# A change to a kernel

A Trainium2 kernel in Tile. Each change is traced through the code before it is run; then its result is given, and at the end why.

## The inputs

The reference program's inputs, by name, type and shape:

~~~text
x: float32 [4, 8, 512, 512]
L0_conv_Wq: float32 [512, 512]
L0_conv_bnq_g: float32 [512]
L0_conv_bnq_b: float32 [512]
L0_conv_bnq_m: float32 [512]
L0_conv_bnq_v: float32 [512]
L0_conv_Wk: float32 [512, 512]
L0_conv_bnk_g: float32 [512]
L0_conv_bnk_b: float32 [512]
L0_conv_bnk_m: float32 [512]
L0_conv_bnk_v: float32 [512]
L0_conv_Wv: float32 [512, 512]
L0_conv_bnv_g: float32 [512]
L0_conv_bnv_b: float32 [512]
L0_conv_bnv_m: float32 [512]
L0_conv_bnv_v: float32 [512]
L0_conv_Wp: float32 [512, 512]
L0_conv_bnp_g: float32 [512]
L0_conv_bnp_b: float32 [512]
L0_conv_bnp_m: float32 [512]
L0_conv_bnp_v: float32 [512]
L0_conv_bias_table: float32 [1023, 8]
L0_conv_gate_scale: float32 [512]
L0_conv_gate_shift: float32 [512]
L1_conv_w: float32 [8, 1, 13, 13]
L2_conv_weight: float32 [8, 8, 3, 3]
L2_conv_bias: float32 [8]
L3_conv_weight: float32 [8, 8, 3, 3]
L3_conv_bias: float32 [8]
~~~

## The kernel

This version passes the check below.

~~~python
import math
from contextlib import ExitStack
import numpy as np
import concourse.bass as bass
import concourse.tile as tile
from concourse import bass_isa, mybir
from concourse._compat import with_exitstack
from concourse.masks import make_identity
F32 = mybir.dt.float32
BF16 = mybir.dt.bfloat16
F16 = mybir.dt.float16
F32R = mybir.dt.float32r
AF = mybir.ActivationFunctionType
ALU = mybir.AluOpType
AX = mybir.AxisListType
PSUM = bass.MemoryType.PSUM
P = 128
T, B, N, D, H = 4, 8, 512, 512, 8
DH = D // H
NC = N // P
G = 4
PAIR = B // G
EPS = 1e-5
MAX_Q = 127.0
ROUND = 12582912.0
K1, R1 = 13, 6
PH, NV = 4, D // 4
W1_IN, W1_OUT = 28, 16
W1_N = N // W1_OUT
X1_R, X1_U = N + 2 * R1, (D + 2 * R1) // PH
SHIFTS = 4
K1_P, M1 = W1_IN * PH, W1_OUT * PH
N_PS1 = 4
W2_ROWS = 16
W_IN, W_STEP, W_ALL = 8, 6, 85
N_PAIRS = (W_ALL + 3) // 4
W2_N = 2 * N_PAIRS - 1
HALF = P // 2
RING = 24
def place(q):
    p, c = divmod(q, 4)
    return p, c // 2, (c % 2) ^ (c // 2)
def windows(k):
    p, j = divmod(k, 2)
    every = [(a, 4 * p + 2 * j + (a ^ j)) for a in range(2)]
    return [(a, q) for a, q in every if q < W_ALL]
def valid(q):
    return 0 if q == 0 else 1, W_IN if q == W_ALL - 1 else W_IN - 1
BN = [f"L0_conv_bn{n}_{s}" for n in "qkvp" for s in "gbmv"]
COLS = BN + ["L0_conv_gate_scale", "L0_conv_gate_shift"]
def shape_constants():
    p = np.arange(P)
    block = (p[:, None] // DH == p[None, :] // DH).astype(np.float32)
    mask2 = np.zeros((2, W_IN, B, W2_N, 2), np.float32)
    for k in range(W2_N):
        for a, q in windows(k):
            mask2[a, slice(*valid(q)), :, k] = 1
    group = p % B // PAIR
    ind = (group[:, None] == np.arange(G)).astype(np.float32)
    same = (group[:, None] == group[None, :]).astype(np.float32)
    slide = np.zeros((K1, PH, W1_IN + W1_OUT - 1, PH), np.float32)
    for d in range(K1):
        slide[d, np.arange(PH), W1_OUT - 1 + d, np.arange(PH)] = 1
    eye = np.zeros((P // PH, PH, SHIFTS, W1_OUT, PH), np.float32)
    for o in range(W1_OUT):
        for f in range(PH):
            eye[o + R1, (f + R1) % PH, (f + R1) // PH, o, f] = 1
    c128 = np.concatenate(
        [block, same, ind, mask2.reshape(P, -1), eye.reshape(P, -1)], 1
    )
    c24 = np.zeros((3, B, 2 * W_IN + 1, B), np.float32)
    for dy in range(3):
        c24[dy, np.arange(B), W_IN - 1 + dy, np.arange(B)] = 1
    return c128, slide.reshape(K1, -1), c24.reshape(3 * B, -1)
@with_exitstack
def network(ctx: ExitStack, tc: tile.TileContext, i: dict, out: bass.AP):
    nc = tc.nc
    x_in = i["x"]
    x1d = [[tc.dram_tile([X1_R, PH * X1_U], F32, name=f"x1_{t}_{b}") for b in range(B)] for t in range(T)]
    x2d = [tc.dram_tile([N * B, D], F32, name=f"x2_{t}") for t in range(T)]
    const = ctx.enter_context(tc.tile_pool(name="const", bufs=1))
    small = ctx.enter_context(tc.tile_pool(name="small", bufs=2))
    n_c = i["c128"].shape[1] - SHIFTS * M1
    c128 = const.tile([P, n_c], F32, name="c128")
    nc.gpsimd.dma_start(c128, i["c128"][:, :n_c])
    at = 0
    def part(n):
        nonlocal at
        at += n
        return c128[:, at - n : at]
    block, same, ind = part(P), part(P), part(G)
    mask2 = part(W2_N * 2)
    ident = const.tile([P, P], F32, name="ident")
    make_identity(nc, ident)
    n_half = PAIR * N * 2
    avg = const.tile([P, P], F32, name="avg")
    nc.vector.memset(avg, 1.0 / n_half)
    avg_quarter = const.tile([P, P], F32, name="avg_quarter")
    nc.vector.memset(avg_quarter, 0.5 / n_half)
    avg_same = const.tile([P, P], F32, name="avg_same")
    nc.vector.tensor_scalar_mul(avg_same, same, 1.0 / n_half)
    neg_half = const.tile([P, 4 * G], F32, name="neg_half")
    nc.vector.memset(neg_half, -0.5)
    def group_stats(stats, n_groups, n, mask, weights, psum, name, n_each=D // 2, bufs=2):
        mean, m2 = stats[:, :, :, 1], stats[:, :, :, 2]
        gs = [P, n_groups]
        buf = small.tile([P, n_groups, n], F32, tag="gbuf", name=f"gbuf_{name}")
        part_sum = small.tile(gs, F32, tag="gsum", name=f"gsum_{name}")
        m = small.tile(gs, F32, tag=f"gmean_{bufs}", name=f"gmean_{name}", bufs=bufs)
        r = small.tile(gs, F32, tag=f"grstd_{bufs}", name=f"grstd_{name}", bufs=bufs)
        masks = mask.unsqueeze(1).to_broadcast([P, n_groups, n]) if mask is not None else None
        def over_partitions(src):
            nc.vector.tensor_reduce(part_sum, src, AX.X, ALU.add)
            ps = psum.tile(gs, F32, tag="misc", name=f"gps_{name}")
            nc.tensor.matmul(ps, lhsT=weights, rhs=part_sum, start=True, stop=True)
            return ps
        if mask is None:
            nc.vector.tensor_copy(m, over_partitions(mean))
        else:
            nc.vector.tensor_mul(buf, mean, masks)
            nc.vector.tensor_copy(m, over_partitions(buf))
        nc.vector.tensor_sub(buf, mean, m.unsqueeze(2).to_broadcast([P, n_groups, n]))
        nc.vector.tensor_mul(buf, buf, buf)
        nc.vector.scalar_tensor_tensor(
            buf, m2, 1.0 / n_each, buf, op0=ALU.mult, op1=ALU.add
        )
        if mask is not None:
            nc.vector.tensor_mul(buf, buf, masks)
        nc.vector.tensor_scalar_add(r, over_partitions(buf), EPS)
        nc.gpsimd.tensor_tensor(r, r, neg_half[:, :n_groups], op=ALU.pow)
        return m, r
    r1 = const.tile([P, G, T], F32, name="r1")
    mr1 = const.tile([P, G, T], F32, name="mr1")
    st1 = [const.tile([P, T, PAIR, NC, 2, 6], F32, name=f"st1_{g}") for g in range(G)]
    band1d = tc.dram_tile([K1_P, B * SHIFTS * M1], F32, name="band1d")
    def norm1(g, psum):
        m, r = group_stats(
            st1[g].rearrange("p t b c k (h z) -> p t (b c k h) z", z=3), T, PAIR * NC * 4, None,
            avg_quarter, psum, f"x1_{g}", n_each=D // 4,
        )
        nc.vector.tensor_copy(r1[:, g, :], r)
        nc.vector.tensor_mul(mr1[:, g, :], m, r)
    with ExitStack() as s:
        layer0(s, tc, i, x_in, x1d, ident, block, avg, group_stats, st1, norm1, band1d)
    def pool(name, bufs=1, **where):
        return tc.tile_pool(name=name, bufs=bufs, reuse_waits="tile", **where)
    late = ctx.enter_context(pool("late", side="right"))
    st2 = late.tile([P, T, B, W1_N // 2 // N_PS1, 6], F32, name="st2")
    m2 = late.tile([P, T, G], F32, name="m2")
    r2 = late.tile([P, T, G], F32, name="r2")
    most = late.tile([P, G], F32, name="most")
    early = {
        "x": ctx.enter_context(pool("x2", 6, side="right")),
        "u": ctx.enter_context(pool("u2", 4, side="right")),
        "y": ctx.enter_context(pool("y2", 2, side="right")),
        "o": ctx.enter_context(pool("o3", 6, side="right")),
    }
    with ExitStack() as s:
        ps_1 = s.enter_context(pool("ps_2", space=PSUM))
        layer1 = Layer1(s, tc, i, x1d, x2d, avg, group_stats, r1, mr1, st2, m2, r2, most, band1d, ps_1, pool)
        layer1.group(0)
        for g in range(1, G):
            if g == 1:
                norm1(G - 1, ps_1)
                w23 = weights23(tc, i, late, early["y"], ps_1, ident)
            layer1.group(g)
        layer1.next_norm(G - 1)
    with ExitStack() as s:
        layers23(
            s, tc, x2d, out, ident, ind, mask2, avg_same, group_stats, m2, r2, most, w23, early, pool
        )
def layer0(s, tc, i, x_in, x1d, ident, block, avg, group_stats, st1, norm1, band1d):
    nc = tc.nc
    half_scale = 0.5 / math.sqrt(D)
    ps_mm = s.enter_context(tc.tile_pool(name="ps_mm", bufs=2, space=PSUM))
    ps_b = s.enter_context(tc.tile_pool(name="ps_b", bufs=2, space=PSUM))
    ps_1 = s.enter_context(tc.tile_pool(name="ps_1", bufs=1, space=PSUM))
    wpool = s.enter_context(tc.tile_pool(name="w0", bufs=1))
    wT = {n: wpool.tile([P, NC, D], F32, name=f"w_{n}") for n in "vkq"}
    c_twice = {n: wpool.tile([P, D], F32, name=f"c2_{n}") for n in "vkp"}
    toep = [wpool.tile([P, H, NC * P + N - P], BF16, name=f"toep_{j}") for j in range(3)]
    wpT = [wpool.tile([P, NC, D], F32R, name=f"wp_{j}") for j in range(2)]
    cols = wpool.tile([P, len(COLS), NC], F32, name="cols")
    a_half = wpool.tile([P, 4, NC], F32, name="a_half")
    c_half = wpool.tile([P, 4, NC], F32, name="c_half")
    xp = s.enter_context(tc.tile_pool(name="x0", bufs=10))
    small0 = s.enter_context(tc.tile_pool(name="s0", bufs=4))
    x1p = s.enter_context(tc.tile_pool(name="x1p", bufs=2))
    state = s.enter_context(tc.tile_pool(name="state", bufs=1))
    work = s.enter_context(tc.tile_pool(name="work", bufs=1))
    def load_weights(n):
        nc.scalar.dma_start(wT[n], i[f"wT_{n}"].rearrange("(c p) e -> p c e", p=P))
    nc.scalar.dma_start(cols.rearrange("p a b -> p (a b)"), i["cols"])
    bn = cols[:, :16, :].rearrange("p (n s) c -> p n s c", s=4)
    ones = wpool.tile([P, P], F32, name="ones")
    nc.vector.memset(ones, 1.0)
    def batch_norms():
        neg_half = wpool.tile([P, 4, NC], F32, name="nh0")
        nc.vector.memset(neg_half, -0.5)
        nc.vector.tensor_scalar_add(a_half, bn[:, :, 3, :], EPS)
        nc.gpsimd.tensor_tensor(a_half, a_half, neg_half, op=ALU.pow)
        nc.vector.tensor_mul(a_half, a_half, bn[:, :, 0, :])
        nc.vector.tensor_scalar_mul(a_half, a_half, 0.5)
        c = c_half[:, :3, :]
        nc.vector.scalar_tensor_tensor(
            c, bn[:, :3, 2, :], -1.0, a_half[:, :3, :], op0=ALU.mult, op1=ALU.mult
        )
        nc.vector.scalar_tensor_tensor(
            c, bn[:, :3, 1, :], 0.5, c, op0=ALU.mult, op1=ALU.add
        )
    def along_free(cols):
        ps = ps_mm.tile([P, D], F32, tag="mm", name="ps_free")
        for c in range(NC):
            diag = work.tile([P, P], F32, tag="diag", name="diag", bufs=2)
            nc.vector.tensor_scalar_mul(diag, ident, cols[:, c : c + 1])
            nc.tensor.matmul(
                ps[:, c * P : (c + 1) * P], lhsT=ones, rhs=diag, start=True, stop=True
            )
        return ps
    def phases(x):
        return x.rearrange("p (v g) -> p g v", g=PH)
    def prepare_in(n):
        j = "qkvp".index(n)
        scale = along_free(a_half[:, j, :])
        for k in range(NC):
            nc.vector.tensor_mul(wT[n][:, k, :], wT[n][:, k, :], scale)
        return nc.scalar.mul(c_twice[n], along_free(c_half[:, j, :]), 2.0).ins
    def prepare_bias():
        n_u = toep[0].shape[2]
        table = i["table"]
        hankel = state.tile([P, 2, n_u], F32, tag="h_o", name="hankel")
        rest = state.tile([P, 2, n_u], F32, tag="h_p", name="rest")
        for h in range(H):
            src, r = hankel[:, h % 2, :], rest[:, h % 2, :]
            nc.scalar.dma_start(
                src, bass.AP(table.tensor, h * (2 * N - 1), [[1, P], [1, n_u]])
            )
            dst = [w[:, h, :] for w in toep]
            nc.scalar.copy(dst[0], src[:, ::-1])
            nc.vector.tensor_sub(r, src[:, ::-1], dst[0])
            nc.scalar.copy(dst[1], r)
            nc.vector.tensor_sub(r, r, dst[1])
            nc.scalar.copy(dst[2], r)
    def load_out():
        wp32 = work.tile([P, NC, D], F32, tag="so", name="wp32")
        nc.scalar.dma_start(wp32, i["wT_p"].rearrange("(c p) e -> p c e", p=P))
        return wp32
    def prepare_out(wp32):
        gate_scale, gate_shift = cols[:, 16, :], cols[:, 17, :]
        shift = ps_1.tile([P, NC], F32, tag="misc", name="shift")
        for e in range(NC):
            for k in range(NC):
                nc.tensor.matmul(
                    shift[:, e : e + 1],
                    lhsT=wp32[:, k, e * P : (e + 1) * P],
                    rhs=gate_shift[:, k : k + 1],
                    start=k == 0,
                    stop=k == NC - 1,
                )
        c = c_half[:, 3, :]
        nc.vector.tensor_sub(c, shift, bn[:, 3, 2, :])
        nc.vector.tensor_mul(c, c, a_half[:, 3, :])
        nc.vector.scalar_tensor_tensor(c, bn[:, 3, 1, :], 0.5, c, op0=ALU.mult, op1=ALU.add)
        nc.scalar.mul(
            c_twice["p"].rearrange("p (g v) -> p g v", g=PH), phases(along_free(c)), 2.0
        )
        scale = work.tile([P, D], F32, tag="v", name="scale_p", bufs=3)
        nc.scalar.copy(scale, along_free(a_half[:, 3, :]))
        for k in range(NC):
            wp = work.tile([P, D], F32, tag="v", name="wp_k", bufs=3)
            nc.vector.scalar_tensor_tensor(
                wp.rearrange("p (g v) -> p g v", g=PH), phases(wp32[:, k, :]),
                gate_scale[:, k : k + 1], phases(scale), op0=ALU.mult, op1=ALU.mult,
            )
            nc.scalar.copy(wpT[0][:, k, :], wp)
            nc.vector.tensor_sub(wp, wp, wpT[0][:, k, :].bitcast(F32))
            nc.scalar.copy(wpT[1][:, k, :], wp)
    def load_x(b, t, name):
        got = []
        for c in range(NC):
            xt = xp.tile([P, D], F32, tag="x", name=f"{name}_{b}_{t}_{c}")
            nc.sync.dma_start(xt, x_in[t, b, c * P : (c + 1) * P, :])
            got.append(xt)
        return got
    def count(xt, stats, pair):
        for c in range(NC):
            nc.vector.bn_stats(stats[:, pair, c, :], xt[c])
    def norm_of(g, t, stats):
        return group_stats(
            stats.rearrange("p b c (h z) -> p (b c h) z", z=3).unsqueeze(1), 1, PAIR * NC * 2,
            None, avg, ps_1, f"x0_{g}_{t}", bufs=2 * T + 1,
        )
    def new_stats(g, t):
        return small0.tile([P, PAIR, NC, 6], F32, tag="st0", name=f"st0_{g}_{t}")
    def fire(v, h, t, c_col, spikes):
        nc.vector.tensor_scalar(spikes, v, 1.0, None, op0=ALU.is_ge)
        if t < T - 1:
            nc.vector.scalar_tensor_tensor(v, v, 1.0, v, op0=ALU.is_lt, op1=ALU.mult)
            if c_col is None:
                nc.scalar.mul(h, v, 0.5)
            else:
                nc.scalar.activation(h, v, AF.Identity, bias=c_col, scale=0.5)
    def neuron_q(ps, c, t, spikes):
        a_col, c_col = a_half[:, 0, c : c + 1], c_half[:, 0, c : c + 1]
        h = h_of["q"][:, c, :]
        v = work.tile([P, N], F32, tag="v", name="v_q", bufs=3)
        if t == 0:
            nc.vector.tensor_scalar(v, ps, a_col, c_col, op0=ALU.mult, op1=ALU.add)
        else:
            nc.vector.scalar_tensor_tensor(v, ps, a_col, h, op0=ALU.mult, op1=ALU.add)
        fire(v, h, t, c_col, spikes)
    def potential(ps, n, c, t):
        before = c_twice[n] if t == 0 else h_of[n][:, c, :]
        v = work.tile([P, D], F32, tag="v", name=f"v_{n}", bufs=3)
        op = nc.vector.scalar_tensor_tensor(v, before, 0.5, ps, op0=ALU.mult, op1=ALU.add)
        potentials.append(op.ins)
        return v
    def keep(v, n, c, t):
        if t < T - 1:
            h = h_of[n][:, c, :]
            nc.vector.scalar_tensor_tensor(h, v, 1.0, v, op0=ALU.is_lt, op1=ALU.mult)
            nc.gpsimd.tensor_add(h, h, c_twice[n])
    def transposed(xt, k, m, r):
        ps = ps_1.tile([P, N], F32, tag="xT", name="ps_xT", bufs=2)
        for c in range(NC):
            nc.tensor.transpose(
                ps[:, c * P : (c + 1) * P], xt[c][:, k * P : (k + 1) * P], ident
            )
        xk = work.tile([P, N], F32, tag="xn", name="xn", bufs=6)
        nc.vector.tensor_scalar(xk, ps, m, r, op0=ALU.subtract, op1=ALU.mult)
        return xk
    def new_spikes():
        return {
            "q": work.tile([P, NC, N], F16, tag="q", name="q"),
            "k": work.tile([P, NC, D], BF16, tag="k", name="k"),
            "v": work.tile([P, NC, D], BF16, tag="vtok", name="vtok"),
        }
    def project_in(n, c, xn, got, t):
        ps = ps_mm.tile([P, D], F32, tag="mm", name="ps_in")
        cut = slice(c * P, (c + 1) * P)
        for k in range(NC):
            lhsT, rhs = (wT["q"][:, k, cut], xn[k]) if n == "q" else (xn[k][:, cut], wT[n][:, k, :])
            mm = nc.tensor.matmul(ps, lhsT=lhsT, rhs=rhs, start=k == 0, stop=k == NC - 1)
        if n == "q":
            neuron_q(ps, c, t, got["q"][:, c, :])
        else:
            v = potential(ps, n, c, t)
            nc.vector.tensor_scalar(got[n][:, c, :], v, 1.0, None, op0=ALU.is_ge)
            keep(v, n, c, t)
        return mm.ins
    def attend(got, t):
        q, k, v = got["q"], got["k"], got["v"]
        kv = ps_1.tile([P, NC, P], F32, tag="misc", name="ps_kv")
        for j in range(NC):
            cut = slice(j * P, (j + 1) * P)
            for c in range(NC):
                nc.tensor.matmul(
                    kv[:, j, :], lhsT=k[:, c, cut], rhs=v[:, c, cut],
                    start=c == 0, stop=c == NC - 1,
                )
        kvb = work.tile([P, NC, P], F16, tag="kvb", name="kvb")
        nc.vector.tensor_mul(kvb, kv, block.unsqueeze(1).to_broadcast([P, NC, P]))
        spikes = work.tile([P, NC, N], F32R, tag="so", name="so")
        for j in range(NC):
            pa = ps_1.tile([P, N], F32, tag="pa", name="ps_a")
            pb = ps_b.tile([P, N], F32, tag="pb", name="ps_b")
            for two in range(2):
                out = slice(two * DH, (two + 1) * DH)
                nc.tensor.matmul(
                    pa[out, :], lhsT=kvb[:, j, out], rhs=q[:, j, :], start=True, stop=True
                )
            for c in range(NC):
                u = P * (NC - 1 - c)
                for z in range(3):
                    for two in range(2):
                        h = 2 * j + two
                        nc.tensor.matmul(
                            pb[two * DH : (two + 1) * DH, :],
                            lhsT=v[:, c, h * DH : (h + 1) * DH],
                            rhs=toep[z][:, h, u : u + N],
                            start=c == 0 and z == 0,
                            stop=c == NC - 1 and z == 2,
                        )
            h = h_of["o"][:, j, :]
            w = work.tile([P, N], F32, tag="v", name="v_o", bufs=3)
            if t == 0:
                nc.scalar.mul(w, pa, half_scale)
            else:
                nc.vector.scalar_tensor_tensor(
                    w, pa, half_scale, h, op0=ALU.mult, op1=ALU.add
                )
            nc.vector.scalar_tensor_tensor(w, pb, 0.5, w, op0=ALU.mult, op1=ALU.add)
            fire(w, h, t, None, spikes[:, j, :])
        return spikes
    def project_out(so, c, xt, b, t):
        dst = x1d[t][b]
        last = D + 2 * R1 - 1
        ps = ps_mm.tile([P, D], F32, tag="mm", name="ps_out")
        for k in range(NC):
            for z in range(2):
                nc.tensor.matmul(
                    ps, lhsT=so[:, k, c * P : (c + 1) * P], rhs=wpT[z][:, k, :],
                    start=k == 0 and z == 0, stop=k == NC - 1 and z == 1,
                )
        v = potential(ps, "p", c, t)
        x1 = x1p.tile([P, PH, X1_U], F32, tag="x1", name=f"x1s_{b}_{t}_{c}")
        by_phase = xt.rearrange("p (v g) -> p g v", g=PH)
        for z in range(2):
            f, u = (2 * z + R1) % PH, (2 * z + R1) // PH
            own = x1[:, f : f + 2, u : u + NV]
            two = slice(2 * z, 2 * z + 2)
            nc.vector.scalar_tensor_tensor(
                own, v.rearrange("p (g v) -> p g v", g=PH)[:, two, :], 1.0,
                by_phase[:, two, :], op0=ALU.is_ge, op1=ALU.add,
            )
            nc.vector.bn_stats(st1[b // PAIR][:, t, b % PAIR, c, z, :], own)
        keep(v, "p", c, t)
        for f in range(PH):
            right = D + R1 + (f - R1 - D) % PH
            for first, end, mirror in ((f, R1, 2 * R1), (right, last + 1, 2 * (last - R1))):
                n = len(range(first, end, PH))
                u, fm, um = first // PH, (mirror - first) % PH, (mirror - first) // PH
                nc.gpsimd.tensor_copy(
                    x1[:, f, u : u + n], x1[:, fm, um - n + 1 : um + 1][:, ::-1]
                )
        flat = x1.rearrange("p f u -> p (f u)")
        at = R1 + c * P
        nc.gpsimd.dma_start(dst[at : at + P, :], flat)
        for n in range(R1):
            if c == 0:
                nc.scalar.dma_start(dst[n : n + 1, :], flat[R1 - n : R1 - n + 1, :])
            if c == NC - 1:
                row = P - 1 - R1 + n
                nc.scalar.dma_start(dst[X1_R - 1 - n : X1_R - n, :], flat[row : row + 1, :])
    steps = [(b, t) for b in range(B) for t in range(T)]
    last = len(steps) - 1
    norms, xs, xns = {}, {}, {}
    potentials = []
    def statistics(g, t, pair, xt):
        key = g, t
        if pair == 0:
            norms[key] = new_stats(g, t)
        count(xt, norms[key], pair)
        if pair == PAIR - 1:
            norms[key] = norm_of(g, t, norms[key])
    def transpose(n, k):
        if n <= last:
            b, t = steps[n]
            xns.setdefault(n, []).append(transposed(xs[n], k, *norms[b // PAIR, t]))
            if k == NC - 1:
                del xs[n]
    def load(n):
        if n <= last:
            xs[n] = load_x(*steps[n], "x")
    load(0)
    bands1(tc, i, band1d, ps_mm, work, state)
    load_weights("v")
    statistics(0, 0, 0, xs[0])
    statistics(0, 0, 1, load_x(1, 0, "xs"))
    batch_norms()
    load_weights("k")
    load_weights("q")
    for k in range(NC):
        transpose(0, k)
    prepare_in("v")
    first = [prepare_in("k")]
    h_of = {n: state.tile([P, NC, N], F32, tag=f"h_{n}", name=f"h_{n}") for n in "vkq"}
    for n in range(-1, last + 1):
        b, t = steps[max(n, 0)]
        if n >= 0:
            with tc.issue_after(did) if n == 0 else ExitStack():
                so = attend(spikes, t)
            residual = load_x(b, t, "xr")
        if n + 1 <= last:
            spikes = new_spikes()
            g, j = divmod(n + 1, PAIR * T)
            if n >= 0:
                load(n + 2)
            if j == 2 and g > 0:
                norm1(g - 1, ps_1)
            if g == 0 and n >= 0 and n + 2 < T:
                statistics(0, n + 2, 0, xs[n + 2])
                statistics(0, n + 2, 1, load_x(1, n + 2, "xs"))
            if g + 1 < G:
                t_next, pair = divmod(j, PAIR)
                statistics(
                    g + 1, t_next, pair, load_x((g + 1) * PAIR + pair, t_next, "xs")
                )
        for a, name in enumerate("vkq"):
            for c in range(NC):
                if n + 1 <= last:
                    did = project_in(name, c, xns[n + 1], spikes, steps[n + 1][1])
                if (n, name, c) == (-1, "v", 0):
                    first += [did, potentials[0]]
                    with ExitStack() as behind:
                        for op in first:
                            behind.enter_context(tc.issue_after(op))
                        load(1)
                        statistics(0, 1, 0, xs[1])
                        statistics(0, 1, 1, load_x(1, 1, "xs"))
                if n >= 0 and a < 2 and c % 2:
                    project_out(so, 2 * a + c // 2, residual[2 * a + c // 2], b, t)
                if a == 2 and c % 2:
                    transpose(n + 2, c // 2)
        if n + 1 <= last:
            del xns[n + 1]
        for k in range(2, NC):
            transpose(n + 2, k)
        if n < 0:
            with ExitStack() as behind:
                for op in first:
                    behind.enter_context(tc.issue_after(op))
                prepare_bias()
                prepare_out(load_out())
            for name in "op":
                h_of[name] = state.tile([P, NC, N], F32, tag=f"h_{name}", name=f"h_{name}")
def bands1(tc, i, band1d, psum, work, state):
    nc = tc.nc
    n_w, n_c = K1 + 2 * (PH - 1), i["c13"].shape[1]
    both = work.tile([K1, n_c + B * n_w], F32, tag="q", name="c13")
    c13 = both[:, :n_c]
    nc.scalar.dma_start(c13, i["c13"])
    w1 = both[:, n_c:].rearrange("k (c d) -> k c d", c=B)
    nc.vector.memset(w1, 0.0)
    taps = w1[:, :, PH - 1 : PH - 1 + K1]
    nc.scalar.dma_start(taps, i["w1"].rearrange("k (c d) -> k c d", c=B))
    band = state.tile([K1_P, B, SHIFTS, M1], F32, tag="h_q", name="band1")
    n_r = 4
    n_s = SHIFTS * PH
    c13 = c13.rearrange("k (f j) -> k f j", f=PH)
    for r0 in range(0, W1_OUT, n_r):
        ps = psum.tile([K1_P, n_r, B, n_s], F32, tag="mm", name="ps_band")
        for r in range(r0, r0 + n_r):
            at = (W1_OUT - 1 - r) * PH
            for f in range(PH):
                nc.tensor.matmul(
                    ps[:, r - r0, :, :].rearrange("p c z -> p (c z)"),
                    lhsT=c13[:, f, at : at + K1_P],
                    rhs=w1[:, :, f : f + n_s],
                    start=f == 0,
                    stop=f == PH - 1,
                )
        for z in range(SHIFTS):
            copy = nc.vector.tensor_copy if z % 2 else nc.scalar.copy
            copy(
                band[:, :, z, r0 * PH : (r0 + n_r) * PH].rearrange("p c (r o) -> p c r o", o=PH),
                ps[:, :, :, z * PH : (z + 1) * PH].rearrange("p r c o -> p c r o")[:, :, :, ::-1],
            )
    nc.scalar.dma_start(band1d, band.rearrange("p c s m -> p (c s m)"))
class Layer1:
    def __init__(
        self, s, tc, i, x1d, x2d, avg, group_stats, r1, mr1, st2, m2, r2, most, band1d, ps_1, pool
    ):
        nc = tc.nc
        self.__dict__.update(
            nc=nc, x1d=x1d, x2d=x2d, avg=avg, group_stats=group_stats, r1=r1, mr1=mr1, st2=st2, m2=m2,
            r2=r2, most=most, ps_1=ps_1,
        )
        self.ps_c = s.enter_context(pool("ps_c", 4, space=PSUM))
        wpool = s.enter_context(pool("w1"))
        self.xp = s.enter_context(pool("x1", 3))
        self.bp = s.enter_context(pool("bt1", 2))
        self.op = s.enter_context(pool("o1", 2))
        self.ends = {}
        self.band = wpool.tile([K1_P, B, SHIFTS, M1], F32, name="band1")
        nc.sync.dma_start(self.band.rearrange("p c s m -> p (c s m)"), band1d)
        self.eye = wpool.tile([K1_P, SHIFTS, M1], F32, name="eye")
        n_eye = SHIFTS * M1
        nc.sync.dma_start(
            self.eye.rearrange("p s m -> p (s m)"), i["c128"][:K1_P, i["c128"].shape[1] - n_eye :]
        )
        taps = wpool.tile([K1, B, K1], F32, name="taps")
        nc.sync.dma_start(taps, i["w1"].rearrange("k (c d) -> k c d", c=B))
        rows = wpool.tile([K1, B], F32, name="w1_rows")
        nc.vector.tensor_reduce(rows, taps, AX.X, ALU.add)
        ones = wpool.tile([K1, P], F32, name="ones")
        nc.vector.memset(ones, 1.0)
        ps = ps_1.tile([P, B], F32, tag="misc", name="ps_sum")
        nc.tensor.matmul(ps, lhsT=ones, rhs=rows, start=True, stop=True)
        self.w_sum = wpool.tile([P, B], F32, name="w_sum")
        nc.vector.tensor_copy(self.w_sum, ps)
    def image(self, g, b, t, off):
        nc = self.nc
        row = PH * X1_U
        n_half = W1_N // 2
        hi, lo = self.ends[g]
        src = self.x1d[t][b]
        xt = self.xp.tile([K1_P, W1_N, X1_U], F32, tag="x", name=f"x1_{b}_{t}")
        for q in range(2):
            w0 = q * n_half
            nc.sync.dma_start(
                xt[:, w0 : w0 + n_half, :],
                bass.AP(
                    src.tensor, src.offset + w0 * W1_OUT * row,
                    [[X1_U, K1_P], [W1_OUT * row, n_half], [1, X1_U]],
                ),
            )
        bt = self.bp.tile([K1_P, SHIFTS, M1], F32, tag="bt", name=f"bt_{b}_{t}")
        nc.vector.scalar_tensor_tensor(
            bt, self.band[:, b, :, :], self.r1[:K1_P, g, t : t + 1], self.eye,
            op0=ALU.mult, op1=ALU.add,
        )
        xo = self.op.tile([P, n_half // N_PS1, N_PS1 * NV], F32, tag="xo", name=f"xo1_{b}_{t}")
        for a in range(n_half // N_PS1):
            ps = self.ps_c.tile([P, N_PS1 * NV], F32, tag="conv", name="ps_conv1")
            for z in range(SHIFTS):
                for q in range(2):
                    w0 = q * n_half + a * N_PS1
                    nc.tensor.matmul(
                        ps[q * M1 : (q + 1) * M1, :],
                        lhsT=bt[:, z, :],
                        rhs=xt[:, w0 : w0 + N_PS1, z : z + NV],
                        start=z == 0,
                        stop=z == SHIFTS - 1,
                    )
            nc.scalar.activation(xo[:, a, :], ps, AF.Identity, bias=off[:, t : t + 1])
            at = b % PAIR
            nc.vector.bn_stats(self.st2[:, t, b, a, :], xo[:, a, :])
            nc.vector.tensor_reduce(hi[:, t, at, a : a + 1], xo[:, a, :], AX.X, ALU.max)
            nc.vector.tensor_reduce(lo[:, t, at, a : a + 1], xo[:, a, :], AX.X, ALU.min)
        dst = self.x2d[t]
        for q in range(2):
            for f in range(PH):
                engine = nc.gpsimd if f % 2 else nc.scalar
                engine.dma_start(
                    bass.AP(
                        dst.tensor, dst.offset + (q * n_half * W1_OUT * B + b) * D + f * NV,
                        [[B * D, W1_OUT], [W1_OUT * B * D, n_half], [1, NV]],
                    ),
                    xo[q * M1 + f : (q + 1) * M1 : PH, :, :].rearrange("p a (w v) -> p (a w) v", v=NV),
                )
    def group(self, g):
        nc = self.nc
        n_a = W1_N // 2 // N_PS1
        self.ends[g] = [
            self.bp.tile([P, T, PAIR, n_a], F32, tag=name, name=f"{name}_{g}") for name in ("hi", "lo")
        ]
        for b in range(g * PAIR, (g + 1) * PAIR):
            off = self.bp.tile([P, T], F32, tag="off", name=f"off_{b}")
            nc.vector.tensor_scalar(
                off, self.mr1[:, g, :], self.w_sum[:, b : b + 1], -1.0, op0=ALU.mult, op1=ALU.mult
            )
            for t in range(T):
                self.image(g, b, t, off)
                if g > 0 and b % PAIR == 0 and t == 0:
                    self.next_norm(g - 1)
    def next_norm(self, g):
        nc = self.nc
        n_a = W1_N // 2 // N_PS1
        m, r = self.group_stats(
            self.st2[:, :, g * PAIR : (g + 1) * PAIR].rearrange(
                "p t b k (h z) -> p t (b k h) z", z=3
            ),
            T, PAIR * n_a * 2, None, self.avg, self.ps_1, f"x2_{g}",
        )
        nc.vector.tensor_copy(self.m2[:, :, g], m)
        nc.vector.tensor_copy(self.r2[:, :, g], r)
        every = [P, T, PAIR * n_a]
        hi, lo = (x.rearrange("p t b a -> p t (b a)") for x in self.ends.pop(g))
        nc.vector.tensor_sub(hi, hi, m.unsqueeze(2).to_broadcast(every))
        nc.vector.tensor_sub(lo, m.unsqueeze(2).to_broadcast(every), lo)
        nc.vector.tensor_tensor(hi, hi, lo, op=ALU.max)
        nc.vector.tensor_mul(hi, hi, r.unsqueeze(2).to_broadcast(every))
        nc.vector.tensor_reduce(self.most[:, g : g + 1], hi, AX.XY, ALU.max)
def weights23(tc, i, pool, scratch, ps_1, ident):
    nc = tc.nc
    def col(name, n=1):
        return pool.tile([P, n], F32, name=name)
    n_taps = 3 * B
    w = {}
    c24 = pool.tile([n_taps, i["c24"].shape[1]], F32, name="c24")
    nc.scalar.dma_start(c24, i["c24"])
    w2 = pool.tile([n_taps, n_taps], F32, name="w2t")
    nc.scalar.dma_start(w2, i["w2"])
    w3 = pool.tile([n_taps, n_taps], F32, name="w3t")
    nc.scalar.dma_start(w3, i["w3"])
    w["b2"], b3 = col("b2"), col("b3")
    nc.scalar.dma_start(w["b2"], i["b2"])
    nc.scalar.dma_start(b3, i["b3"])
    w["b23"] = col("b23")
    nc.vector.tensor_add(w["b23"], w["b2"], b3)
    def banded(taps, dtype, name, firsts):
        band = pool.tile([P, len(firsts), 3, HALF], dtype, name=name)
        for b, first in enumerate(firsts):
            ps = ps_1.tile([P, W_IN, n_taps], F32, tag="misc", name=f"ps_{name}")
            for row in range(W_IN):
                at = (W_IN - first - row) * B
                for a in range(2):
                    nc.tensor.matmul(
                        ps[a * HALF : (a + 1) * HALF, row, :], lhsT=c24[:, at : at + HALF],
                        rhs=taps, start=True, stop=True,
                    )
            for dx in range(3):
                nc.vector.tensor_copy(
                    band[:, b, dx, :].rearrange("p (r c) -> p r c", c=B),
                    ps[:, :, dx * B : (dx + 1) * B],
                )
        return band
    w["band3"] = band3 = banded(w3, F32, "band3", (-1, 1))
    w["sum3"] = pool.tile([P, 2, HALF], F32, name="sum3")
    nc.vector.tensor_add(w["sum3"], band3[:, :, 0, :], band3[:, :, 1, :])
    nc.vector.tensor_add(w["sum3"], w["sum3"], band3[:, :, 2, :])
    w["eye3"] = pool.tile([P, 2, 3, HALF], F32, name="eye3")
    nc.vector.memset(w["eye3"], 0.0)
    nc.vector.tensor_add(
        w["eye3"][:, 0, 1, B:], ident[:, : HALF - B], ident[:, HALF : P - B]
    )
    nc.vector.tensor_add(
        w["eye3"][:, 1, 1, : HALF - B], ident[:, B:HALF], ident[:, HALF + B :]
    )
    wall = scratch.tile([P, 2, D], F32, tag="y", name="wall")
    wall = wall.rearrange("p n d -> p (n d)")[:, : n_taps * n_taps]
    nc.scalar.dma_start(wall, bass.AP(i["w2"].tensor, 0, [[0, P], [1, n_taps * n_taps]]))
    w["sw"] = sw = col("sw")
    nc.vector.tensor_reduce(sw, wall, AX.X, ALU.max, apply_absolute_value=True)
    nc.vector.reciprocal(sw, sw)
    nc.vector.tensor_scalar_mul(sw, sw, MAX_Q)
    nc.vector.tensor_scalar_mul(w2, w2, sw[:n_taps])
    nc.vector.tensor_scalar(w2, w2, MAX_Q, -MAX_Q, op0=ALU.min, op1=ALU.max)
    nc.vector.tensor_scalar(w2, w2, ROUND, ROUND, op0=ALU.add, op1=ALU.subtract)
    w["band2"] = banded(w2, BF16, "band2", (0,))
    w["xq"] = [pool.tile([P, 2, D + 4], BF16, name=f"xq_{j}") for j in range(3)]
    for xq in w["xq"]:
        nc.gpsimd.memset(xq, 0.0)
    w["st3"] = [pool.tile([P, W2_N, 6], F32, name=f"st3_{j}") for j in range(2)]
    for st3 in w["st3"]:
        nc.gpsimd.memset(st3, 0.0)
    w["inv"] = col("inv")
    w["m"], w["r"] = col("m_own", T), col("r_own", T)
    w["mr"] = col("mr_own", T)
    return w
def layers23(
    s, tc, x2d, out, ident, ind, mask2, avg_same, group_stats, m2, r2, most, w, early, pool
):
    nc = tc.nc
    ps_1 = s.enter_context(pool("ps_3", space=PSUM))
    ps_2 = s.enter_context(pool("ps_q", 3, space=PSUM))
    ps_3 = s.enter_context(pool("ps_r", 4, space=PSUM))
    wpool = s.enter_context(pool("w2", 2))
    one = wpool.tile([P, 1], F32, name="most_1")
    nc.vector.tensor_reduce(one, most, AX.X, ALU.max)
    ps = ps_1.tile([1, P], F32, tag="misc", name="ps_most")
    nc.tensor.transpose(ps, one, ident)
    top = wpool.tile([1, 1], F32, name="top")
    nc.vector.tensor_reduce(top, ps, AX.X, ALU.max)
    nc.vector.reciprocal(top, top)
    nc.vector.tensor_scalar_mul(top, top, MAX_Q)
    ones = wpool.tile([1, P], F32, name="ones_1")
    nc.vector.memset(ones, 1.0)
    ps = ps_1.tile([P, 1], F32, tag="misc", name="ps_top")
    nc.tensor.matmul(ps, lhsT=ones, rhs=top, start=True, stop=True)
    sx = wpool.tile([P, 1], F32, name="sx")
    nc.vector.tensor_copy(sx, ps)
    nc.vector.tensor_mul(w["inv"], sx, w["sw"])
    nc.vector.reciprocal(w["inv"], w["inv"])
    for mine, src in ((w["m"], m2), (w["r"], r2)):
        own = wpool.tile([P, T, G], F32, tag="own", name="own")
        nc.vector.tensor_mul(own, src, ind.unsqueeze(1).to_broadcast([P, T, G]))
        nc.vector.tensor_reduce(mine, own, AX.X, ALU.add)
    nc.vector.tensor_scalar_mul(w["r"], w["r"], sx)
    nc.vector.scalar_tensor_tensor(
        w["mr"], w["m"], -1.0, w["r"], op0=ALU.mult, op1=ALU.mult
    )
    x3 = s.enter_context(pool("x3")).tile([P, 2 * RING, D + 2], F32, name="x3")
    def tiles(p):
        return [k for k in (2 * p, 2 * p + 1) if k < W2_N]
    def slot(t, p):
        return 2 * ((t * N_PAIRS + p) % RING)
    ahead, ready = {}, {}
    def load(t, p):
        ahead[t, p] = xt = early["x"].tile([P, 2, D], F32, tag="x", name=f"x2_{t}_{p}")
        src = x2d[t]
        first, second = (dict(windows(k)) for k in (2 * p, 2 * p + 1))
        for a, q in first.items():
            n = 2 if a in second else 1
            step = second[a] - q if n == 2 else 1
            nc.sync.dma_start(
                xt[a * HALF : (a + 1) * HALF, :n, :],
                bass.AP(
                    src.tensor, src.offset + q * W_STEP * B * D,
                    [[D, HALF], [step * W_STEP * B * D, n], [1, D]],
                ),
            )
    def quantise(t, p):
        n, n_p = len(tiles(p)), HALF * len(windows(tiles(p)[-1]))
        x = ahead.pop((t, p))[:n_p, :n, :]
        u = early["u"].tile([P, 2, D], F32, tag="u", name="u2")
        y = early["y"].tile([P, 2, D], F32, tag="y", name="y2")
        nc.gpsimd.tensor_copy(
            u[:n_p, :n, :].rearrange("p n (v g) -> p n v g", g=PH),
            x.rearrange("p n (g v) -> p n v g", g=PH),
        )
        nc.scalar.activation(
            y[:n_p, :n, :], u[:n_p, :n, :], AF.Identity, bias=w["mr"][:n_p, t : t + 1],
            scale=w["r"][:n_p, t : t + 1],
        )
        xq = w["xq"][(t * N_PAIRS + p) % 3]
        nc.vector.tensor_scalar(
            xq[:n_p, :n, 2 : D + 2], y[:n_p, :n, :], ROUND, ROUND, op0=ALU.add, op1=ALU.subtract
        )
        ready[t, p] = u, xq
    def layer2(t, p):
        ks = tiles(p)
        n_p = HALF * len(windows(ks[-1]))
        u, xq = ready.pop((t, p))
        s0 = slot(t, p)
        st3 = w["st3"][t % 2]
        for j, k in enumerate(ks):
            ps = ps_2.tile([P, D], F32, tag="conv2", name="ps_conv2")
            for dx in range(3):
                for a, _ in windows(k):
                    half = slice(a * HALF, (a + 1) * HALF)
                    mm = nc.tensor.matmul(
                        ps[half, :], lhsT=w["band2"][half, 0, dx, :], rhs=xq[half, j, dx + 1 : dx + 1 + D],
                        start=dx == 0, stop=dx == 2,
                    )
            own = x3[:n_p, s0 + j, 1 : D + 1]
            nc.vector.scalar_tensor_tensor(
                own, ps[:n_p, :], w["inv"][:n_p], u[:n_p, j, :], op0=ALU.mult, op1=ALU.add
            )
            nc.vector.bn_stats(st3[:n_p, k, :], own)
        return mm.ins
    pairs = x3[:, :, 1 : D + 1].rearrange("p (n j) d -> p n j d", j=2)
    def halos(t, p0, p1):
        for c in range(4):
            first = max(p0, 1) if c == 0 else p0
            n = min(p1, (W_ALL - c + 3) // 4) - first
            _, j, a = place(c)
            before, j_b, a_b = place(c + 3)
            for q0, q1, n_q in split(t, first, n, before - 1):
                here = pairs[a * HALF : (a + 1) * HALF, q0 : q0 + n_q, j, :]
                there = pairs[a_b * HALF : (a_b + 1) * HALF, q1 : q1 + n_q, j_b, :]
                end = (W_IN - 1) * B
                nc.sync.dma_start(here[:B], there[W_STEP * B : (W_STEP + 1) * B])
                nc.sync.dma_start(there[end : end + B], here[B : 2 * B])
    def split(t, p, n, back):
        while n > 0:
            q0, q1 = slot(t, p) // 2, slot(t, p + back) // 2
            now = min(n, RING - q0, RING - q1)
            yield q0, q1, now
            n, p = n - now, p + now
    def norm3(t):
        st3 = w["st3"][t % 2].rearrange("p k (h z) -> p (k h) z", z=3)
        nc.vector.tensor_scalar_add(st3[:, :, 1], st3[:, :, 1], w["b2"])
        m, r = group_stats(
            st3.unsqueeze(1), 1, W2_N * 2, mask2, avg_same, ps_1, f"x3_{t}"
        )
        zero = wpool.tile([P, 1], F32, tag="zero", name="zero")
        nc.vector.tensor_sub(zero, m, w["b2"])
        band = wpool.tile([P, 2, 3, HALF], F32, tag="band", name="band_t", bufs=1)
        nc.vector.scalar_tensor_tensor(
            band, w["band3"], r, w["eye3"], op0=ALU.mult, op1=ALU.add
        )
        scaled = wpool.tile([P, 1], F32, tag="scaled", name="scaled")
        nc.vector.tensor_mul(scaled, zero, r)
        ps = ps_1.tile([P, 1], F32, tag="misc", name="ps_const")
        for a in range(2):
            half = slice(a * HALF, (a + 1) * HALF)
            nc.tensor.matmul(
                ps[half, :], lhsT=w["sum3"][half, a, :], rhs=scaled[half, :], start=True, stop=True
            )
        const = wpool.tile([P, 1], F32, tag="const", name="const")
        nc.vector.tensor_sub(const, w["b23"], ps)
        return zero, band, const
    def layer3(t, p, zero, band, const):
        ks = tiles(p)
        s0 = slot(t, p)
        n_p = HALF * len(windows(ks[-1]))
        edge = x3[:n_p, s0 : s0 + len(ks), 0 : D + 2 : D + 1]
        nc.gpsimd.tensor_copy(edge, zero[:n_p].unsqueeze(2).to_broadcast([n_p, len(ks), 2]))
        ps = [ps_3.tile([P, D], F32, tag="conv3", name="ps_conv3") for _ in ks]
        for dx in range(3):
            for j, k in enumerate(ks):
                for a, q in windows(k):
                    half = slice(a * HALF, (a + 1) * HALF)
                    b = 1 if q == W_ALL - 1 else a ^ j
                    nc.tensor.matmul(
                        ps[j][b * HALF : (b + 1) * HALF, :], lhsT=band[half, b, dx, :],
                        rhs=x3[half, s0 + j, dx : dx + D],
                        start=dx == 0, stop=dx == 2,
                    )
        for j, k in enumerate(ks):
            q = 4 * p + 2 * j
            used = slice(HALF if q == W_ALL - 1 else 0, P)
            o = early["o"].tile([P, D], F32, tag="o", name="o3")
            nc.scalar.activation(o[used], ps[j][used], AF.Identity, bias=const[used])
            row, n = q * W_STEP + 1, 2 * W_STEP
            at = 2 * B
            if q == 0:
                row, n, at = row - 1, n + 1, at - B
            if q == W_ALL - 1:
                n, at = W_STEP + 1, HALF
            engine = nc.sync if j else nc.scalar
            engine.dma_start(
                out[t, :, row : row + n, :].rearrange("c r w -> r c w"), o[at : at + n * B, :]
            )
    chunks = [0, 11, 19, N_PAIRS]
    n_all = T * N_PAIRS
    for n in range(n_all + N_PAIRS + 1):
        if n < n_all:
            for m in range(6) if n == 0 else [n + 5]:
                if m < n_all:
                    load(*divmod(m, N_PAIRS))
            for m in range(2) if n == 0 else [n + 1]:
                if m < n_all:
                    quantise(*divmod(m, N_PAIRS))
            t, p = divmod(n, N_PAIRS)
            did = layer2(t, p)
            if p + 1 in chunks:
                halos(t, chunks[chunks.index(p + 1) - 1], p + 1)
        if n > N_PAIRS:
            t, p = divmod(n - N_PAIRS - 1, N_PAIRS)
            if p == 0:
                norm = norm_next
            with tc.issue_after(did):
                layer3(t, p, *norm)
        if n < n_all and n % N_PAIRS == N_PAIRS - 1:
            norm_next = norm3(n // N_PAIRS)
def kernel(**inputs):
    import concourse.bacc as bacc
    from concourse.bass_utils import run_bass_kernel_spmd
    a = {k: np.asarray(v) for k, v in inputs.items()}
    c128, c13, c24 = shape_constants()
    taps = (2, 1, 3, 0)
    arrays = {
        "x": a["x"],
        **{f"wT_{n}": a[f"L0_conv_W{n}"].T for n in "qkvp"},
        "cols": np.stack([a[n] for n in COLS]).reshape(len(COLS), NC, P).transpose(2, 0, 1).reshape(P, -1),
        "table": a["L0_conv_bias_table"].T,
        "w1": a["L1_conv_w"][:, 0].transpose(1, 0, 2).reshape(K1, B * K1),
        "w2": a["L2_conv_weight"].transpose(taps).reshape(3 * B, 3 * B),
        "w3": a["L3_conv_weight"].transpose(taps).reshape(3 * B, 3 * B),
        "b2": np.tile(a["L2_conv_bias"], W2_ROWS)[:, None],
        "b3": np.tile(a["L3_conv_bias"], W2_ROWS)[:, None],
        "c128": c128,
        "c13": c13,
        "c24": c24,
    }
    arrays = {k: np.ascontiguousarray(v) for k, v in arrays.items()}
    nc = bacc.Bacc("TRN2", target_bir_lowering=False, num_devices=1)
    aps = {
        k: nc.dram_tensor(f"in_{k}", v.shape, F32, kind="ExternalInput").ap()
        for k, v in arrays.items()
    }
    out = nc.dram_tensor("out_0", (T, B, N, D), F32, kind="ExternalOutput").ap()
    with tile.TileContext(nc) as tc:
        network(tc, aps, out)
    got = run_bass_kernel_spmd(nc, [{f"in_{k}": v for k, v in arrays.items()}], core_ids=[0])
    return got.results[0]["out_0"]
~~~

## The check

Each version is built for the chip and then run in the instruction-level simulator with its race detector on. The run must end, and the outputs must be finite and agree with the reference within bounds. A version can fail by a data race, a semaphore race, a deadlock, NaN or inf, wrong values, a read of memory that it has not written, or a refusal by the build. The simulator fills memory that was never written with NaN and refuses most reads of bytes that still belong to an earlier tile. Tile gives a tile its slot at its first write; tiles of one tag take their slots in the order in which the code first writes them, while other ready work may be reordered; a deadlock over slots is found when the kernel is built. The race detector takes semaphore waits and drains, with what follows from them, as order. Queue order serves between TensorE's matmuls and transposes, except in the row-tile case below; on another engine it does not order a compute instruction's write after an earlier compute instruction's read, whatever the distance. It also counts as data races, when nothing orders them, two engines on one PSUM bank and 32-partition quadrant, reads included; two matmuls from different row tiles of one tiling mode into one bank and quadrant; and two Pool instructions in which different Q7 cores both read or both write the same 16 partitions, the cores being counted from each operand's start partition. A wait on an engine's compute instruction covers its earlier compute instructions. Most reads of SBUF or PSUM bytes last written under another tensor's name are refused, padding included.

## Change 1, to the kernel above

~~~diff
--- before.py
+++ after.py
@@ -36,7 +36,8 @@
 N_PAIRS = (W_ALL + 3) // 4
 W2_N = 2 * N_PAIRS - 1
 HALF = P // 2
-RING = 24
+LAG = 3
+RING = 23 + LAG
 def place(q):
     p, c = divmod(q, 4)
     return p, c // 2, (c % 2) ^ (c // 2)
@@ -101,7 +102,7 @@
     nc.vector.tensor_scalar_mul(avg_same, same, 1.0 / n_half)
     neg_half = const.tile([P, 4 * G], F32, name="neg_half")
     nc.vector.memset(neg_half, -0.5)
-    def group_stats(stats, n_groups, n, mask, weights, psum, name, n_each=D // 2, bufs=2):
+    def group_steps(stats, n_groups, n, mask, weights, psum, name, n_each=D // 2, bufs=2):
         mean, m2 = stats[:, :, :, 1], stats[:, :, :, 2]
         gs = [P, n_groups]
         buf = small.tile([P, n_groups, n], F32, tag="gbuf", name=f"gbuf_{name}")
@@ -111,14 +112,16 @@
         masks = mask.unsqueeze(1).to_broadcast([P, n_groups, n]) if mask is not None else None
         def over_partitions(src):
             nc.vector.tensor_reduce(part_sum, src, AX.X, ALU.add)
+            yield
             ps = psum.tile(gs, F32, tag="misc", name=f"gps_{name}")
             nc.tensor.matmul(ps, lhsT=weights, rhs=part_sum, start=True, stop=True)
+            yield
             return ps
         if mask is None:
-            nc.vector.tensor_copy(m, over_partitions(mean))
+            nc.vector.tensor_copy(m, (yield from over_partitions(mean)))
         else:
             nc.vector.tensor_mul(buf, mean, masks)
-            nc.vector.tensor_copy(m, over_partitions(buf))
+            nc.vector.tensor_copy(m, (yield from over_partitions(buf)))
         nc.vector.tensor_sub(buf, mean, m.unsqueeze(2).to_broadcast([P, n_groups, n]))
         nc.vector.tensor_mul(buf, buf, buf)
         nc.vector.scalar_tensor_tensor(
@@ -126,9 +129,16 @@
         )
         if mask is not None:
             nc.vector.tensor_mul(buf, buf, masks)
-        nc.vector.tensor_scalar_add(r, over_partitions(buf), EPS)
+        nc.vector.tensor_scalar_add(r, (yield from over_partitions(buf)), EPS)
         nc.gpsimd.tensor_tensor(r, r, neg_half[:, :n_groups], op=ALU.pow)
         return m, r
+    def group_stats(*args, **kwargs):
+        steps = group_steps(*args, **kwargs)
+        while True:
+            try:
+                next(steps)
+            except StopIteration as end:
+                return end.value
     r1 = const.tile([P, G, T], F32, name="r1")
     mr1 = const.tile([P, G, T], F32, name="mr1")
     st1 = [const.tile([P, T, PAIR, NC, 2, 6], F32, name=f"st1_{g}") for g in range(G)]
@@ -167,7 +177,7 @@
         layer1.next_norm(G - 1)
     with ExitStack() as s:
         layers23(
-            s, tc, x2d, out, ident, ind, mask2, avg_same, group_stats, m2, r2, most, w23, early, pool
+            s, tc, x2d, out, ident, ind, mask2, avg_same, group_steps, m2, r2, most, w23, early, pool
         )
 def layer0(s, tc, i, x_in, x1d, ident, block, avg, group_stats, st1, norm1, band1d):
     nc = tc.nc
@@ -730,7 +740,7 @@
     w["mr"] = col("mr_own", T)
     return w
 def layers23(
-    s, tc, x2d, out, ident, ind, mask2, avg_same, group_stats, m2, r2, most, w, early, pool
+    s, tc, x2d, out, ident, ind, mask2, avg_same, group_steps, m2, r2, most, w, early, pool
 ):
     nc = tc.nc
     ps_1 = s.enter_context(pool("ps_3", space=PSUM))
@@ -786,10 +796,11 @@
         x = ahead.pop((t, p))[:n_p, :n, :]
         u = early["u"].tile([P, 2, D], F32, tag="u", name="u2")
         y = early["y"].tile([P, 2, D], F32, tag="y", name="y2")
-        nc.gpsimd.tensor_copy(
-            u[:n_p, :n, :].rearrange("p n (v g) -> p n v g", g=PH),
-            x.rearrange("p n (g v) -> p n v g", g=PH),
-        )
+        for j in range(n):
+            nc.gpsimd.tensor_copy(
+                u[:n_p, j, :].rearrange("p (v g) -> p v g", g=PH),
+                x[:, j, :].rearrange("p (g v) -> p v g", g=PH),
+            )
         nc.scalar.activation(
             y[:n_p, :n, :], u[:n_p, :n, :], AF.Identity, bias=w["mr"][:n_p, t : t + 1],
             scale=w["r"][:n_p, t : t + 1],
@@ -831,8 +842,8 @@
                 here = pairs[a * HALF : (a + 1) * HALF, q0 : q0 + n_q, j, :]
                 there = pairs[a_b * HALF : (a_b + 1) * HALF, q1 : q1 + n_q, j_b, :]
                 end = (W_IN - 1) * B
-                nc.sync.dma_start(here[:B], there[W_STEP * B : (W_STEP + 1) * B])
-                nc.sync.dma_start(there[end : end + B], here[B : 2 * B])
+                nc.gpsimd.dma_start(here[:B], there[W_STEP * B : (W_STEP + 1) * B])
+                nc.gpsimd.dma_start(there[end : end + B], here[B : 2 * B])
     def split(t, p, n, back):
         while n > 0:
             q0, q1 = slot(t, p) // 2, slot(t, p + back) // 2
@@ -842,17 +853,18 @@
     def norm3(t):
         st3 = w["st3"][t % 2].rearrange("p k (h z) -> p (k h) z", z=3)
         nc.vector.tensor_scalar_add(st3[:, :, 1], st3[:, :, 1], w["b2"])
-        m, r = group_stats(
+        m, r = yield from group_steps(
             st3.unsqueeze(1), 1, W2_N * 2, mask2, avg_same, ps_1, f"x3_{t}"
         )
         zero = wpool.tile([P, 1], F32, tag="zero", name="zero")
         nc.vector.tensor_sub(zero, m, w["b2"])
-        band = wpool.tile([P, 2, 3, HALF], F32, tag="band", name="band_t", bufs=1)
+        band = wpool.tile([P, 2, 3, HALF], F32, tag="band", name="band_t")
         nc.vector.scalar_tensor_tensor(
             band, w["band3"], r, w["eye3"], op0=ALU.mult, op1=ALU.add
         )
         scaled = wpool.tile([P, 1], F32, tag="scaled", name="scaled")
         nc.vector.tensor_mul(scaled, zero, r)
+        yield
         ps = ps_1.tile([P, 1], F32, tag="misc", name="ps_const")
         for a in range(2):
             half = slice(a * HALF, (a + 1) * HALF)
@@ -861,7 +873,8 @@
             )
         const = wpool.tile([P, 1], F32, tag="const", name="const")
         nc.vector.tensor_sub(const, w["b23"], ps)
-        return zero, band, const
+        norms[t] = zero, band, const
+        yield
     def layer3(t, p, zero, band, const):
         ks = tiles(p)
         s0 = slot(t, p)
@@ -890,13 +903,13 @@
                 row, n, at = row - 1, n + 1, at - B
             if q == W_ALL - 1:
                 n, at = W_STEP + 1, HALF
-            engine = nc.sync if j else nc.scalar
-            engine.dma_start(
+            nc.sync.dma_start(
                 out[t, :, row : row + n, :].rearrange("c r w -> r c w"), o[at : at + n * B, :]
             )
     chunks = [0, 11, 19, N_PAIRS]
     n_all = T * N_PAIRS
-    for n in range(n_all + N_PAIRS + 1):
+    norms, norm = {}, iter(())
+    for n in range(n_all + N_PAIRS + LAG):
         if n < n_all:
             for m in range(6) if n == 0 else [n + 5]:
                 if m < n_all:
@@ -904,18 +917,18 @@
             for m in range(2) if n == 0 else [n + 1]:
                 if m < n_all:
                     quantise(*divmod(m, N_PAIRS))
-            t, p = divmod(n, N_PAIRS)
-            did = layer2(t, p)
-            if p + 1 in chunks:
-                halos(t, chunks[chunks.index(p + 1) - 1], p + 1)
-        if n > N_PAIRS:
-            t, p = divmod(n - N_PAIRS - 1, N_PAIRS)
-            if p == 0:
-                norm = norm_next
+            did = layer2(*divmod(n, N_PAIRS))
+        next(norm, None)
+        t, p = divmod(n - 1, N_PAIRS)
+        if 0 <= t < T and p + 1 in chunks:
+            halos(t, chunks[chunks.index(p + 1) - 1], p + 1)
+        if n >= N_PAIRS + LAG:
+            t, p = divmod(n - N_PAIRS - LAG, N_PAIRS)
             with tc.issue_after(did):
-                layer3(t, p, *norm)
+                layer3(t, p, *norms[t])
         if n < n_all and n % N_PAIRS == N_PAIRS - 1:
-            norm_next = norm3(n // N_PAIRS)
+            norm = norm3(n // N_PAIRS)
+        next(norm, None)
 def kernel(**inputs):
     import concourse.bacc as bacc
     from concourse.bass_utils import run_bass_kernel_spmd
~~~

### Trace

1. The hunks, in order.
- Constants: `LAG = 3`, `RING` 24 → 26. Touches `x3` (shape `[P, 52, 514]`), `slot`, `split`.
- `group_stats` becomes generator `group_steps`, with yields around the `misc` matmul; a wrapper keeps the old name. Touches tags `gbuf`, `gsum`, `gmean_2`, `grstd_2`, `gmean_9`, `grstd_9`, PSUM `misc`.
- `layers23` receives `group_steps`.
- `quantise`: one Pool copy into `u` becomes one per `j`.
- `halos`: DMAs move from `nc.sync` to `nc.gpsimd`, on `x3`.
- `norm3`: generator; `band` loses `bufs=1` and takes the pool's 2; result stored in `norms[t]`.
- `layer3`: all output DMAs on `nc.sync`.
- Main loop: trip count, `halos` one trip later, `layer3` lag, two `next(norm, None)` per trip.

2. Constants. `N_PAIRS = 88 // 4 = 22`, `W2_N = 43`, `n_all = 88`, loop `range(113)`, `chunks = [0, 11, 19, 22]`. `layer3` runs at `n >= 25` with index `n - 25`, from 0 to 87, so all 88 pairs are emitted.

3. Wrapper. `group_stats` drains the generator and returns `end.value = (m, r)`. Layer 0 and `Layer1` emit the same instructions in the same order.

4. Is `norms[t]` set before `layer3` reads it? `norm3` has five segments ending in a yield before the last: A (to the first `tensor_reduce`), B (matmul), C (to the second reduce), D (matmul), E (`r`, `zero`, `band`, `scaled`), then F (`ps_const`, `const`, `norms[t] = ...`).
- For t = 0: created at n = 21, A at the end of 21.
- B and C in trip 22, D and E in trip 23, F at the first `next` of trip 24.
- `layer3(0, 0)` is at n = 25.
- For t = 3: created at 87, F at 90, first use at 25 + 66 = 91. The `next` calls stand outside `if n < n_all`, so they still run.
Each generator ends long before the next one replaces it 22 trips later.

5. `st3 = w["st3"][t % 2]`. Segment A follows `layer2(t, 21)` in the same trip. The last read, `m2` in C, is at 22t + 22. The buffer is rewritten by `layer2(t + 2, 0)` at 22t + 44. The `b2` added to mean columns never rewritten (k = 42, half without a window) is masked by `mask2`, and the count of additions is unchanged.

6. Slots across the yields. Could a held tile block a later first write? `misc` in `ps_3` pool has one slot: `gps` is written in B and read in C, written in D and read in E, and `ps_const` is written and read in F. No other code in the loop allocates `misc`. `gbuf`, `gsum`, `m`, `r` have 2 slots with one generator alive.
- `zero`, `band` of t + 1 are written at trip 22t + 45 and `const` at 22t + 46, while `layer3(t, 21)` at 22t + 46 still reads those of t. Two are live, and `pool("w2", 2)` gives two.
- Those of t + 2 are written at 22t + 67 (`zero`, `band`) and 22t + 68 (`const`), after t's last reader.
With `bufs=1` on `band` this would have been a cycle; the removed `bufs=1` closes it. `scaled` lives from E to F only.

7. Ring reuse. Global pair g is written by `layer2` at trip g and read by `layer3` at trip g + 25. The slot is rewritten at g + 26, so the code order is read before overwrite. In trip n, `layer2` writes slot n mod 26 and `layer3` reads (n − 25) mod 26 = (n + 1) mod 26. These differ: at n = 25, slots 25 and 0; at n = 51, slots 25 and 0; at n = 87, slots 9 and 10.

8. Halo timing. `divmod(n - 1, 22)`: at n = 0 it gives t = −1 and is rejected.
- `halos(t, 0, 11)` runs at 22t + 11, `(11, 19)` at 22t + 19, `(19, 22)` at 22t + 22.
- For t = 3 the last is at n = 88, where `0 <= t < T` holds. At n = 89, t = 4 and it is rejected.
All precede `layer3(t, 0)` at 22t + 25. Do they touch a pair now overwritten? For c = 0, `place(3) = (0, 1, 0)`, back = −1; for c = 1..3, `before = 1`, back = 0. So the pairs touched are p0 − 1 to p1 − 1 of time t. The extra `layer2` emitted before them is global pair 22t + p1, in a different slot: the span is at most 12, below 26. The `bn_stats` reads of those rows come earlier in code order, as before.

9. `split` with RING = 26. t = 1, c = 1, p = 0, n = 11: q0 = q1 = 22, now = 4; then q0 = 0, now = 7. For c = 0, first = 1, n = 10: q0 = 23, q1 = 22, now = 3; then p = 4: q0 = 0, q1 = 25, now = 1; then q0 = 1, q1 = 0, now = 6. Every index stays within the 26 pairs of `pairs`.

10. Halos on the Pool queue. They are plain fp32 SBUF-to-SBUF copies of 8 partitions × up to 11 rows of 2 KiB, partition in dim 0, at most 88 descriptor pairs each. The Trainium skill, "DMA: Bandwidth & Descriptors", states that DMAs are ordered only by completion semaphores, whichever queue issues them; nothing here is hand-synchronised, and Tile derives the waits from the accesses to `x3`. Neighbours on Pool are the `u` copies, the `edge` copy and the `pow` of `group_steps`. Each waits only on work earlier in code order, so no cycle forms.

11. The split `u` copy. Two consecutive Pool instructions, j = 0 and 1. Both read `x[:, j, :]` from partition 0 and write `u[:n_p, j, :]` from partition 0, so the same Q7 core serves the same 16 partitions in both. The bytes are disjoint. For p = 21, `tiles` gives [42], n = 1; `windows(42)` gives q = 84 only, so n_p = 64, and one copy covers what the activation reads. Shapes `[n_p, 128, 4]` match on both sides.

12. Output DMAs on `nc.sync`. Each `o` tile (6 slots) is written by ScalarE and read by its DMA. A load issued later waits for an `x` slot released by `quantise`, earlier in code order. With `issue_after(did)`, `did` is a matmul of the same or an earlier trip, and stays `layer2(3, 21)` for n ≥ 88. The PSUM row-tile pattern of `layer2` and `layer3` is unchanged: halves write different quadrants.

13. SBUF space per partition during `layers23`, in bytes.
- `x3`: 52 × 514 × 4 = 106,912 (was 98,688).
- `early`: x 24,576, u 16,384, y 8,192, o 12,288, total 61,440.
- `late`: `xq` 6,192, `st3` 2,064, `st2` 3,072, `band3` and `eye3` 3,072, `sum3` 512, `band2` 384, c24, w2, w3 and columns about 1,200; total about 16,500.
- `const`: `c128` 346 × 4 = 1,384, four 512-byte tiles, `st1` 4 × 1,536 = 6,144, small tiles; about 9,800.
- `small`: `gbuf` 2 × 512 plus columns, under 2,000.
- `w2`: `band` 2 × 1,536, `ones` 2 × 512, columns; about 4,700.
The sum is about 201,400. The Trainium skill, "SBUF — State Buffer", gives about 208 KiB = 212,992 usable, leaving about 11 KiB. PSUM stays at 1 + 3 + 4 = 8 banks.

14. PSUM neighbours. B's matmul writes the `misc` bank while VectorE and ScalarE work on `conv2` and `conv3` tiles, which are separate live tiles in separate banks. The reads in C and E depend on the matmul through the same tile.

15. Weighing. No step reaches a fault. The riskiest new access is `layer2`'s write into a ring slot one trip after `layer3` read it, closed by `RING = 23 + LAG` against the lag `N_PAIRS + LAG` = 25. Next is the overlap of two `band` tiles, closed by dropping `bufs=1`. The remaining doubt lies in the approximate space sum and in the Pool-queue halos next to Pool copies on `x3`. The version is expected to pass.

Verdict before the run: it passes the check (chance of passing: 82 in 100).

### Result

The version passed the check. It also gave the right result on a Trainium2 chip.

## Why change 1 passed

A near version read memory that it had not written, or went out of bounds:

~~~text
RuntimeError: Attempt to read data for sbuf tensor x3_17443 (id: 1758) accessed memory that's potentially conflicting with
  - x_7_3_2_14065 (line 291, id: 1512)
  - xr_7_2_1_14495 (line 291, id: 1545)
  - xr_7_2_2_14497 (line 291, id: 1546)
  - xr_7_2_3_14499 (line 291, 
~~~

From that version to this one:

~~~diff
--- before.py
+++ after.py
@@ -921,5 +921,5 @@
         next(norm, None)
         t, p = divmod(n - 1, N_PAIRS)
-        if t < T and p + 1 in chunks:
+        if 0 <= t < T and p + 1 in chunks:
             halos(t, chunks[chunks.index(p + 1) - 1], p + 1)
         if n >= N_PAIRS + LAG:
~~~

The change holds at the moved `halos` call, which now takes its pair from `divmod(n - 1, N_PAIRS)`. At n = 0 this gives t = −1, p = 21, and p + 1 = 22 is in `chunks`. The `0 <=` in `if 0 <= t < T and p + 1 in chunks` rejects that trip. Before the change, `divmod(n, N_PAIRS)` inside `if n < n_all` never gave a negative t.

The near version tested `t < T` only, so `halos(-1, 19, 22)` ran at n = 0. `slot(-1, p)` wraps: (−22 + 18..21) mod 26 gives ring pairs 22 to 25, while `layer2(0, 0)` had written only pair 0. The halo DMAs read those unwritten rows of `x3`. The message names a read of `x3_17443` in conflict with `x_7_3_2_14065` and `xr_7_2_1_14495`, tiles of `load_x` in layer 0 that held those bytes earlier. The part shown names no instruction; a halo DMA is likely the reader, since the guard is the only difference.

The rule comes from the check: most reads of bytes last written under another tensor's name are refused. On a chip what that stray call wrote would likely be overwritten by later `layer2` writes (not run). The passing version also gave the right result on a chip.

The trace in hindsight. The forecast was right. Step 8 decided it: "at n = 0 it gives t = −1 and is rejected", the guard the near version lacked, though step 15 did not rank it riskiest. Step 13 holds on a recount: `c128` has 2 × 128 + 4 + 86 = 346 columns, and "c24 ... about 1,200" and the sum are estimates. Step 6 is wrong that `bufs=1` on `band` "would have been a cycle", and step 15 repeats it. In the kernel above, `norm3(t + 1)` writes `band` at the end of trip 22t + 43 and `layer3(t, 21)` reads the old one at 22t + 44, with one slot, and that version passes. The new code keeps the same one-trip distance, and `layer3(t, 21)` needs nothing from the new `band`, so one slot would more likely have cost a wait than a deadlock (not run). The result settles the space doubt and the Pool-queue halos beside Pool copies on `x3`.

To carry over. When a call in a pipelined loop is delayed by indexing with `n - 1`, run the first trip by hand: `divmod` of −1 gives a negative quotient with a valid-looking remainder, and a ring's modulo turns it into an in-range slot that has not been written.
